# A change to a kernel

A Trainium2 kernel in Tile for eight cores. Each change is traced through the code before it is run; then its result is given, and at the end why.

## The inputs

From the reference program:

~~~python
kernel_name = 'mk_adj_ffn_d1_adj_r2_bdda69'
~~~

The reference program's inputs, by name, type and shape, before any split over the cores:

~~~text
x: bfloat16 [8192, 128]
adj: bfloat16 [8192, 8192]
L0_gnn_gcn_w: bfloat16 [128, 128]
L0_gnn_gcn_b: bfloat16 [128]
L0_gnn_ln_g: bfloat16 [128]
L0_gnn_ln_b: bfloat16 [128]
L0_gnn_w_in: bfloat16 [128, 512]
L0_gnn_conv_w: bfloat16 [256, 4]
L0_gnn_conv_b: bfloat16 [256]
L0_gnn_w_xp: bfloat16 [256, 40]
L0_gnn_w_dt: bfloat16 [8, 256]
L0_gnn_b_dt: bfloat16 [256]
L0_gnn_A_log: bfloat16 [256, 16]
L0_gnn_D_skip: bfloat16 [256]
L0_gnn_w_out: bfloat16 [256, 128]
L0_ffn_W_ih: bfloat16 [512, 128]
L0_ffn_W_hh: bfloat16 [512, 128]
L0_ffn_b_ih: bfloat16 [512]
L0_ffn_b_hh: bfloat16 [512]
L0_ffn_W_lin: bfloat16 [2, 128]
L0_ffn_b_lin: bfloat16 [2]
L0_ffn_fw_att: bfloat16 [1, 128]
L0_ffn_bw_att: bfloat16 [1, 128]
~~~

## The kernel

This version passes the check below.

~~~python
import numpy as np
import concourse.bass as bass
from concourse import masks, mybir
A = mybir.ActivationFunctionType
O = mybir.AluOpType
BF = mybir.dt.bfloat16
F32 = mybir.dt.float32
U32 = mybir.dt.uint32
G8 = [list(range(8))]
P = 128
NSEG = 4
NITER = 6
ADJ_BUFS = 3
ON_PE = [False] * 8 + [True] * 8
GATES = (0, 3, 1, 2)
EXP_LN = "natural_log_exp_and_others"
def input_shard_spec():
    return {}
class Stage:
    def __init__(self, work, after=(), done=None, lat=0.2, take=None, free=None, need=None, at=0.0):
        self.work, self.after, self.done, self.lat = work, after, done, lat
        self.take, self.free, self.need, self.at = take, free, need, at
class Planner:
    def __init__(self, start):
        self.free_at = {e: start for e in ("PE", "ACT", "DVE", "POOL", "SP", "DMA")}
        self.times = {}
        self.locked = {}
        self.streams = []
    def add(self, gen, prio, at=0.0):
        st = next(gen, None)
        if st is not None:
            self.streams.append([gen, prio, at, st])
    def start(self, e):
        gen, prio, at, st = e
        if any(k not in self.times for k in st.after):
            return None
        if (st.take and st.take in self.locked) or (st.need and st.need in self.locked):
            return None
        r = max([at, st.at] + [self.times[k] for k in st.after])
        return max(r, self.free_at[st.work[0][0]]), r
    def run(self):
        while self.streams:
            best = None
            for e in self.streams:
                t = self.start(e)
                if t is not None and (best is None or (t[0], e[1]) < best[0]):
                    best = ((t[0], e[1]), e, t[1])
            assert best is not None, [(e[1], e[3].after, e[3].take, e[3].need) for e in self.streams]
            _, e, r = best
            st = e[3]
            for eng, dur in st.work:
                b = max(self.free_at[eng], r)
                r = self.free_at[eng] = b + dur
                r += 0.2
            r += st.lat - 0.2
            e[2] = r
            if st.done:
                self.times[st.done] = r
            if st.take:
                self.locked[st.take] = True
            nxt = next(e[0], None)
            if st.free:
                self.locked.pop(st.free)
            if nxt is None:
                self.streams.remove(e)
            else:
                e[3] = nxt
class Kernel:
    def __init__(self, tc, ins, outs):
        self.tc, self.nc, self.ins, self.out = tc, tc.nc, ins, outs[0]
    def load_x(self, wp):
        nc = self.nc
        self.xl = wp.tile([P, 2, 2, 2, P], BF, name="xl")
        xv = self.ins["x"].rearrange("(h p r f) d -> p r h (f d)", h=2, p=P, r=8)
        for h in range(2):
            (nc.sync, nc.scalar)[h].dma_start(
                out=self.xl[:, h].rearrange("p b e d -> p (b e d)"),
                in_=xv[:, bass.ds(self.pid, 1), h].rearrange("p o f -> p (o f)"),
            )
        self.xo = wp.tile([P, NSEG, 2, P], BF, name="xo")
        self.ident = wp.tile([P, P], BF, name="ident")
        masks.make_identity(nc, self.ident[:])
        self.eps = wp.tile([P, 1], F32, name="eps")
        nc.gpsimd.memset(self.eps[:], 1e-5)
        nc.scalar.preload_act_table_set(EXP_LN)
        self.rows_in = wp.tile([16, P], BF, name="rows_in")
        nc.gpsimd.memset(self.rows_in[:], 0.0)
        self.ones_row = wp.tile([1, 512], BF, name="ones_row")
    def fetch(self, q, name, shape, src, dtype=BF):
        t = self.wp.tile(shape, dtype, name=name)
        q.dma_start(out=t[:] if len(src.shape) == len(shape) else t[:].rearrange("p a b -> p (a b)"), in_=src)
        return t
    def load_consts_early(self):
        nc, ins, get = self.nc, self.ins, self.fetch
        g = lambda k: ins["L0_gnn_" + k]
        f = lambda k: ins["L0_ffn_" + k]
        row = lambda ap: ap.unsqueeze(0)
        ac, po = nc.scalar, nc.gpsimd
        R = self.rows_in
        self.gcn_w = get(ac, "gcn_w", [P, P], g("gcn_w")[:, :])
        self.gcn_b = get(ac, "gcn_b", [1, P], row(g("gcn_b")[:]))
        ac.dma_start(out=R[0:1], in_=row(g("ln_g")[:]))
        ac.dma_start(out=R[1:2], in_=row(g("ln_b")[:]))
        ac.dma_start(out=R[2:4], in_=g("D_skip").rearrange("(m p) -> m p", p=P))
        ac.dma_start(out=R[4:5], in_=f("fw_att")[:, :])
        ac.dma_start(out=R[5:6], in_=f("bw_att")[:, :])
        ac.dma_start(out=R[6:8], in_=f("W_lin")[:, :])
        flat = g("A_log").rearrange("c n -> (c n)")
        for m in range(2):
            ac.dma_start(
                out=R[8 + 2 * m : 10 + 2 * m],
                in_=flat[bass.ds(self.pid * 256 + m * 2048, 256)].rearrange("(h l) -> h l", h=2),
            )
        self.w_in = get(po, "w_in", [P, 512], g("w_in")[:, :])
        self.cw = get(po, "cw", [1, 1024], row(g("conv_w")[:, :].rearrange("c k -> (c k)")))
        self.w_xp = get(po, "w_xp", [P, 2, 40], g("w_xp").rearrange("(m p) k -> p m k", p=P))
        self.w_dt = get(po, "w_dt", [8, 256], g("w_dt")[:, :])
        self.conv_row = get(po, "conv_row", [1, 256], row(g("conv_b")[:]))
        self.dt_row = get(po, "dt_row", [1, 256], row(g("b_dt")[:]))
    def load_consts_late(self):
        nc, ins, get = self.nc, self.ins, self.fetch
        g = lambda k: ins["L0_gnn_" + k]
        po = nc.gpsimd
        po.memset(self.ones_row[:], 1.0)
        oh = np.zeros((32, 4, 8, 16), np.float32)
        for t in range(4):
            for c in range(8):
                oh[8 * t + c, t, c, :] = 1.0
        tab = nc.inline_tensor(oh.reshape(32, 512), name="oh_tab")
        self.oh = get(po, "oh", [32, 4, P], tab[:, :])
        tab = nc.inline_tensor(
            np.ascontiguousarray(oh.reshape(32, 4, 128).transpose(2, 1, 0)).reshape(128, 128), name="ohT_tab"
        )
        self.ohT = get(po, "ohT", [P, 4, 32], tab[:, :])
        self.w_out = get(po, "w_out", [P, 2, P], g("w_out").rearrange("(m p) d -> p m d", p=P))
    def load_consts_last(self):
        nc, ins, get = self.nc, self.ins, self.fetch
        f = lambda k: ins["L0_ffn_" + k]
        row = lambda ap: ap.unsqueeze(0)
        po = nc.gpsimd
        xv = ins["x"].rearrange("(s r j p) d -> s p r j d", s=NSEG, r=8, j=2)
        for s in range(NSEG):
            yield Stage([("POOL", 0.7), ("DMA", 0.4)])
            po.dma_start(
                out=self.xo[:, s],
                in_=xv[s][:, bass.ds(self.gpid, 1)].rearrange("p r j d -> p (r j) d"),
            )
        yield Stage([("POOL", 0.7), ("DMA", 0.8)])
        self.wih = get(po, "wih", [P, 4, P], f("W_ih").rearrange("(g p) d -> p g d", p=P))
        yield Stage([("POOL", 0.7), ("DMA", 0.8)])
        self.whh = get(po, "whh", [P, 4, P], f("W_hh").rearrange("(g p) d -> p g d", p=P))
        yield Stage([("POOL", 1.0)])
        self.lb2 = self.wp.tile([2, 512], BF, name="lb2")
        po.dma_start(out=self.lb2[0:1], in_=row(f("b_ih")[:]))
        po.dma_start(out=self.lb2[1:2], in_=row(f("b_hh")[:]))
        yield Stage([("POOL", 1.0)], lat=3.0, done="last")
        self.blin = get(po, "blin", [P, 2], row(f("b_lin")[:]).to_broadcast([P, 2]))
        n = np.arange(32)
        before = (n[None, None, :] < (np.arange(4)[None, :] * 8 + np.arange(8)[:, None])[:, :, None]).astype(np.float32)
        tab = nc.inline_tensor(before.reshape(8, 128), name="before_tab")
        self.before = get(po, "before", [P, 4, 32], tab[bass.ds(self.gpid, 1), :].to_broadcast([P, P]), F32)
    def prep_vectors(self, wp, pp):
        nc = self.nc
        ps = pp.tile([P, 8, P], BF, name="tp")
        nc.tensor.transpose(ps[:, 0, 0:16], self.rows_in[:], self.ident[0:16, 0:16])
        self.vec = wp.tile([P, 16], F32, name="vec")
        nc.scalar.activation(self.vec[:], ps[:, 0, 0:16], A.Copy)
        place = dict(ln_g=(0, 1), ln_b=(1, 1), D=(2, 2), fw=(4, 1), bw=(5, 1), W0=(6, 1), W1=(7, 1), alog=(8, 4))
        self.v = {k: self.vec[:, a : a + w] for k, (a, w) in place.items()}
    def prep_weights(self, wp, pp):
        nc = self.nc
        w_xp = self.w_xp
        self.wk = wp.tile([P, 4, 256], BF, name="wk")
        for h in range(2):
            cs = pp.tile([P, 512], F32, name="rep")
            nc.tensor.matmul(
                cs[:], self.ones_row[:, 0:P], self.cw[:, h * 512 : h * 512 + 512], start=True, stop=True
            )
            nc.vector.tensor_mul(
                self.wk[:, :, h * P : h * P + P],
                self.w_in[:, h * P : h * P + P].unsqueeze(1).to_broadcast([P, 4, P]),
                cs[:].rearrange("p (c k) -> p k c", k=4),
            )
        ps = pp.tile([P, 8, P], BF, name="tp")
        for m in range(2):
            nc.tensor.transpose(ps[0:8, m], w_xp[:, m, 0:8], self.ident[:])
        xpT = wp.tile([8, 2, P], BF, name="xpT")
        nc.vector.tensor_copy(xpT[:], ps[0:8, 0:2])
        self.wc = wp.tile([P, 2, 256], BF, name="wc")
        pw = pp.tile([P, 512], F32, name="misc", bufs=1)
        for m in range(2):
            nc.tensor.matmul(pw[:, m * 256 : m * 256 + 256], xpT[:, m], self.w_dt[:], start=True, stop=True)
        nc.vector.tensor_copy(self.wc[:].rearrange("p m c -> p (m c)"), pw[:])
        self.Aneg = wp.tile([P, 4], F32, name="Aneg")
        nc.scalar.activation(self.Aneg[:], self.v["alog"], A.Exp)
        nc.vector.tensor_scalar(self.Aneg[:], self.Aneg[:], -1.0, None, O.mult)
    def prep_lstm(self, wp, pp):
        nc = self.nc
        self.wihT = wp.tile([P, 4, P], BF, name="wihT")
        self.whhT = wp.tile([P, 4, P], BF, name="whhT")
        for key, dst in (("wih", self.wihT), ("whh", self.whhT)):
            yield Stage([("PE", 0.25), ("ACT", 0.5)], after=["last"])
            src = getattr(self, key)
            ps = pp.tile([P, 8, P], BF, name="tp")
            for k in range(4):
                nc.tensor.transpose(ps[:, k], src[:, GATES[k]], self.ident[:])
            nc.scalar.activation(dst[:], ps[:, 0:4], A.Copy)
        yield Stage([("POOL", 1.0)])
        e = nc.gpsimd
        self.ones2 = wp.tile([2, 512], BF, name="ones2")
        e.memset(self.ones2[:], 1.0)
        self.thr = wp.tile([P, 1], F32, name="thr")
        e.tensor_sub(self.thr[:], self.blin[:, 0:1], self.blin[:, 1:2])
        self.fmb = wp.tile([P, 1], F32, name="fmb")
        e.tensor_sub(self.fmb[:], self.v["fw"], self.v["bw"])
        nfw = wp.tile([P, 1], F32, name="nfw")
        e.tensor_scalar(nfw[:], self.v["fw"], -1.0, None, O.mult)
        self.diag = {}
        for key, sc in (("2", 2.0), ("nfw", nfw[:]), ("fmb", self.fmb[:])):
            yield Stage([("POOL", 0.65)])
            t = wp.tile([P, P], BF, name="diag" + key)
            e.tensor_scalar(t[:], self.ident[:], sc, None, O.mult)
            self.diag[key] = t
        yield Stage([("POOL", 0.9)])
        self.W1c = wp.tile([P, P], BF, name="W1c")
        e.tensor_copy(self.W1c[:], self.v["W1"].to_broadcast([P, P]))
        self.W0c = wp.tile([P, P], BF, name="W0c")
        e.tensor_scalar(self.W0c[:], self.v["W0"].to_broadcast([P, P]), -1.0, None, O.mult)
    def rstd(self, out, var):
        nc = self.nc
        nc.scalar.activation(out, var, A.Ln, bias=self.eps[:])
        nc.scalar.activation(out, out, A.Exp, scale=-0.5)
    def norm_x(self, sp, dst):
        nc, tc = self.nc, self.tc
        xl = self.xl[:].rearrange("p h b e d -> p (h b e) d")
        dv = dst[:].rearrange("p h (r b) e d -> p h r (b e d)", r=8)
        mine = sp.tile([P, 8, P], BF, name="xn_mine", bufs=1)
        mv = sp.tile([P, 8, 2], F32, name="mv", bufs=1)
        rs = sp.tile([P, 8], F32, name="rs8", bufs=1)
        with tc.collective(replica_groups=G8, shared_outs=[dst[:]], sems=1) as cc:
            (r,) = cc.sems
            n = 0
            for h in range(2):
                sl = slice(4 * h, 4 * h + 4)
                for i in range(4 * h, 4 * h + 4):
                    st = sp.tile([P, 6], F32, name="st", bufs=4)
                    nc.vector.bn_stats(st[:], xl[:, i])
                    nc.vector.bn_aggr(mv[:, i], st[:])
                self.rstd(rs[:, sl], mv[:, sl, 1])
            for h in range(2):
                sl = slice(4 * h, 4 * h + 4)
                for i in range(4 * h, 4 * h + 4):
                    (nc.gpsimd if i % 4 == 3 else nc.vector).tensor_scalar(
                        mine[:, i], xl[:, i], mv[:, i, 0:1], rs[:, i : i + 1], O.subtract, O.mult
                    )
                n += cc.remote_dma_broadcast_einops(
                    dv[:, h], mine[:, sl].rearrange("p i d -> p (i d)"), remote_sem=r, repeat="R p f -> S p R f"
                )
            cc.wait_inc(r, n, acquire=[dst[:]])
    def load_adj(self, n):
        nc = self.nc
        s, j, h = n // 4, n // 2 % 2, n % 2
        cols = slice(h * 4096, h * 4096 + 4096)
        raw = self.pools["adj"].tile([P, 4096], BF, name="raw")
        if ON_PE[n]:
            av = self.ins["adj"].rearrange("(s r j p) k -> s j r p k", s=NSEG, r=8, j=2)
            nc.sync.dma_start(
                out=raw[:], in_=av[s][j][bass.ds(self.pid, 1), :, cols].rearrange("r p k -> (r p) k")
            )
        else:
            av = self.ins["adj"].rearrange("(s r j g p) k -> s j r p g k", s=NSEG, r=8, j=2, g=4)
            for a in range(4):
                lo = h * 4096 + a * 1024
                nc.sync.dma_start(
                    out=raw[32 * a : 32 * a + 32].rearrange("p (g k) -> p g k", g=4),
                    in_=av[s][j][bass.ds(self.pid, 1), :, :, lo : lo + 1024].rearrange("r p g k -> (r p) g k"),
                )
        self.raws[n] = raw
    def adj_loads(self):
        for n in range(ADJ_BUFS, 16):
            yield Stage(
                [("SP", 0.4 if ON_PE[n] else 1.6), ("DMA", 3.18)], after=["flip%d" % (n - ADJ_BUFS)],
                done="raw%d" % n, lat=2.2,
            )
            self.load_adj(n)
    def adj_flips(self):
        nc = self.nc
        unit = 0
        for n in range(16):
            after = ["raw%d" % n] + (["used%d" % (n - 3)] if n >= 3 else [])
            if ON_PE[n]:
                for i in range(4):
                    if unit >= 2:
                        after.append("unit%d" % (unit - 2))
                    on_dve = self.plan.free_at["DVE"] + 1.0 < self.plan.free_at["ACT"]
                    yield Stage(
                        [("PE", 0.5), ("DVE", 0.65) if on_dve else ("ACT", 0.95)], after=after, done="unit%d" % unit
                    )
                    if i == 0:
                        raw = self.raws.pop(n)
                        aT = self.aTs[n] = self.pools["adjT"].tile([P, 4096], BF, name="aT")
                        rv = raw[:].rearrange("p (k b e) -> p b e k", b=16, e=2)
                    ps = self.pools["psum"].tile([P, 8, P], BF, name="tp")
                    for k in range(8):
                        nc.tensor.transpose(ps[:, k], rv[:, i * 4 + k // 2, k % 2], self.ident[:])
                    dst, src = aT[:, i * 1024 : i * 1024 + 1024], ps[:].rearrange("p k r -> p (k r)")
                    if on_dve:
                        nc.vector.tensor_copy(dst, src)
                    else:
                        nc.scalar.activation(dst, src, A.Copy)
                    self.plan.times["aT%d.%d" % (n, i)] = self.plan.times["unit%d" % unit]
                    unit += 1
            else:
                for i in range(2):
                    yield Stage([("DVE", 1.2)], after=after, done="half%d.%d" % (n, i))
                    if i == 0:
                        raw = self.raws.pop(n)
                        aT = self.aTs[n] = self.pools["adjT"].tile([P, 4096], BF, name="aT")
                    sl = slice(i * 2048, i * 2048 + 2048)
                    nc.vector.transpose(
                        out=aT[:, sl].bitcast(U32).rearrange("p (q r) -> p q r", r=32),
                        in_=raw[:, sl].bitcast(U32).rearrange("p (g c b) -> p g b c", g=2, c=32),
                    )
                for i in range(4):
                    self.plan.times["aT%d.%d" % (n, i)] = self.plan.times["half%d.1" % n]
            self.plan.times["flip%d" % n] = self.plan.times["aT%d.3" % n]
    def adj_products(self):
        nc = self.nc
        for n in range(16):
            blk, h = n // 2, n % 2
            for i in range(4):
                last = h == 1 and i == 3
                yield Stage(
                    [("PE", 0.55)] + ([("ACT", 0.25)] if last else []), after=["aT%d.%d" % (n, i), "xn"],
                    done="agg%d" % blk if last else "used%d" % n if i == 3 else None,
                )
                aT = self.aTs[n]
                if h + i == 0:
                    agg = self.pools["psum"].tile([P, P], F32, name="agg", bufs=1)
                for k in range(8):
                    b, e = i * 4 + k // 2, k % 2
                    if ON_PE[n]:
                        moving = aT[:, (2 * b + e) * P : (2 * b + e) * P + P]
                    else:
                        moving = aT[:].rearrange("p (g b r e) -> p b e g r", g=4, b=16, r=32)[:, b, e]
                    nc.tensor.matmul(
                        agg[:], self.xn[:, h, b, e], moving, start=h + i + k == 0, stop=last and k == 7
                    )
                if last:
                    aggT = self.pools["work"].tile([P, P], BF, name="aggT", bufs=4)
                    nc.scalar.activation(aggT[:], agg[:], A.Copy)
                    self.plan.times["used%d" % n] = self.plan.times["agg%d" % blk]
                    self.plan.add(self.rows(blk, aggT), 3)
    def rows(self, b, aggT):
        nc = self.nc
        sp, pp = self.pools["work"], self.pools["psum"]
        s, j = b // 2, b % 2
        if j == 0:
            self.hT[s] = self.pools["seg"].tile([P, 4 + 256], BF, name="hT")
        hT = self.hT[s]
        yield Stage([("PE", 0.15), ("ACT", 0.25)], after=["agg%d" % b], need="misc")
        hp = pp.tile([P, 512], F32, name="misc", bufs=1)
        nc.tensor.matmul(hp[:, 0:P], aggT[:], self.gcn_w[:], start=True, stop=False)
        nc.tensor.matmul(hp[:, 0:P], self.ones_row[:, 0:P], self.gcn_b[:], start=False, stop=True)
        hr = sp.tile([P, P], F32, name="hr", bufs=3)
        nc.scalar.activation(hr[:], hp[:, 0:P], A.Relu)
        yield Stage([("DVE", 0.5)])
        st = sp.tile([P, 6], F32, name="st", bufs=4)
        mv = sp.tile([P, 2], F32, name="mv1", bufs=3)
        nc.vector.bn_stats(st[:], hr[:])
        nc.vector.bn_aggr(mv[:], st[:])
        yield Stage([("ACT", 0.45)])
        rs = sp.tile([P, 1], F32, name="rs1", bufs=3)
        self.rstd(rs[:], mv[:, 1:2])
        yield Stage([("DVE", 0.3)])
        hn = sp.tile([P, P], BF, name="hn", bufs=3)
        nc.vector.tensor_scalar(hn[:], hr[:], mv[:, 0:1], rs[:], O.subtract, O.mult)
        yield Stage([("PE", 0.1), ("ACT", 0.4)], done="hT%d" % b)
        ps = pp.tile([P, 8, P], BF, name="tp")
        nc.tensor.transpose(ps[:, 0], hn[:], self.ident[:])
        nc.scalar.activation(
            hT[:, 4 + j * P : 4 + j * P + P], ps[:, 0], A.Identity, bias=self.v["ln_b"], scale=self.v["ln_g"]
        )
        if j == 1:
            self.plan.add(self.front(s), 2)
    def front(self, s):
        nc, tc = self.nc, self.tc
        sp, pp, seg = self.pools["work"], self.pools["psum"], self.pools["seg"]
        yield Stage(
            [("POOL", 1.0)], after=["hT%d" % (2 * s), "hT%d" % (2 * s + 1)], lat=1.8, take="front"
        )
        hT = self.hT.pop(s)
        edge = seg.tile([P, 9, 4], BF, name="edge")
        if s == 0:
            nc.vector.memset(edge[:, 0], 0.0)
        else:
            nc.gpsimd.tensor_copy(edge[:, 0], self.last_edge[:, 8])
        with tc.collective(replica_groups=G8, shared_outs=[edge[:, 1:9]], sems=1) as cc:
            (r,) = cc.sems
            n = cc.remote_dma_broadcast_einops(
                edge[:, 1:9], hT[:, 256:260], remote_sem=r, repeat="R p c -> S p R c"
            )
            cc.wait_inc(r, n, acquire=[edge[:, 1:9]])
        yield Stage([("POOL", 0.2)])
        nc.gpsimd.tensor_copy(hT[:, 0:4], edge[:, bass.ds(self.gpid, 1)].rearrange("p o c -> p (o c)"))
        self.last_edge = edge
        yield Stage([("PE", 1.5), ("ACT", 3.6)])
        sz = seg.tile([P, 2, 256], BF, name="sz")
        u = sp.tile([P, 2, 256], BF, name="u")
        flat = lambda t: t[:].rearrange("p m t -> p (m t)")
        zp = pp.tile([P, 512], F32, name="fr")
        for m in range(2):
            nc.tensor.matmul(
                zp[:, m * 256 : m * 256 + 256],
                self.w_in[:, 256 + m * P : 256 + m * P + P],
                hT[:, 4:260],
                start=True,
                stop=True,
            )
        xc = pp.tile([P, 512], F32, name="fr")
        for m in range(2):
            o = xc[:, m * 256 : m * 256 + 256]
            for k in range(4):
                nc.tensor.matmul(o, self.wk[:, k, m * P : m * P + P], hT[:, 1 + k : 257 + k], start=k == 0, stop=False)
            nc.tensor.matmul(o, self.conv_row[:, m * P : m * P + P], self.ones_row[:, 0:256], start=False, stop=True)
        nc.scalar.activation(flat(sz), zp[:], A.Silu)
        nc.scalar.activation(flat(u), xc[:], A.Silu)
        nc.scalar.preload_act_table_set(EXP_LN)
        yield Stage([("PE", 0.9), ("DVE", 0.65), ("ACT", 0.3)])
        dp = pp.tile([P, 512], F32, name="fr")
        for m in range(2):
            o = dp[:, m * 256 : m * 256 + 256]
            for k in range(2):
                nc.tensor.matmul(o, self.wc[:, k, m * P : m * P + P], u[:, k], start=k == 0, stop=False)
            nc.tensor.matmul(o, self.dt_row[:, m * P : m * P + P], self.ones_row[:, 0:256], start=False, stop=True)
        bc = pp.tile([P, 512], F32, name="fr")
        for k in range(2):
            nc.tensor.matmul(bc[0:32, 0:256], self.w_xp[:, k, 8:40], u[:, k], start=k == 0, stop=k == 1)
        sf = sp.tile([P, 512], F32, name="sf", bufs=1)
        nc.vector.tensor_scalar(sf[:], dp[:], 30.0, None, O.min)
        bcs = sp.tile([32, 256], BF, name="bcs")
        nc.scalar.activation(bcs[:], bc[0:32, 0:256], A.Copy)
        yield Stage([("ACT", 1.1)])
        nc.scalar.activation(sf[:], sf[:], A.Exp)
        nc.scalar.activation(sf[:], sf[:], A.Ln, bias=1.0)
        yield Stage([("DVE", 1.2)])
        dd = sp.tile([P, 2, 2, 256], BF, name="dd")
        half = lambda t: t[:].rearrange("p (m t) -> p m t", m=2)
        nc.vector.tensor_tensor(dd[:, :, 0], half(sf), half(dp), O.max)
        nc.vector.tensor_mul(dd[:, :, 1], dd[:, :, 0], u[:])
        yield Stage([("POOL", 1.2), ("DMA", 1.1)], lat=2.2, done="sent%d" % s, free="front")
        uds = seg.tile([P, 2, 256], BF, name="uds")
        rx = self.pools["dram"].tile([32, 2, 8, 256], BF, name="rx")
        bca = self.pools["dram"].tile([32, 8, 256], BF, name="bca")
        with tc.collective(replica_groups=G8, shared_outs=[rx[:], bca[:]], sems=1) as cc:
            (sem,) = cc.sems
            n = 0
            for m in range(2):
                n += cc.remote_dma_broadcast_einops(
                    rx[m * 16 : m * 16 + 16], dd[:, m], remote_sem=sem, rearrange="R (S q) v t -> S q v R t"
                )
            n += cc.remote_dma_broadcast_einops(bca[:], bcs[:], remote_sem=sem, repeat="R p t -> S p R t")
            cc.wait_inc(sem, n, acquire=[rx[:], bca[:]])
        self.ready[s] = (rx, bca, sz, uds)
        self.plan.add(self.scan_loads(s), 1)
        yield Stage([("DVE", 0.8)], done="uds%d" % s)
        for m in range(2):
            nc.vector.scalar_tensor_tensor(
                uds[:, m], u[:, m], self.v["D"][:, m : m + 1], sz[:, m], O.mult, O.mult
            )
    def scan_loads(self, s):
        nc = self.nc
        rx, bca, _, _ = self.ready[s]
        sp = self.pools["scan"]
        T = 2048
        old = ["scan%d.1" % (4 * s - 5)] if s >= 2 else []
        yield Stage([("SP", 0.4), ("DMA", 0.4)], after=["sent%d" % s] + old, done="dt%d" % s, lat=2.2)
        dt = sp.tile([32, T], BF, name="dt")
        nc.sync.dma_start(out=dt[:], in_=rx[:, 0].rearrange("c r t -> c (r t)"))
        rep = {}
        self.reps[s] = (dt, rep)
        self.plan.add(self.dtu_loads(s), 1)
        for key, lo in (("B", 0), ("C", 16)):
            yield Stage([("SP", 0.6), ("DMA", 1.6)], after=["sent%d" % s] + old, done="%s%d" % (key, s), lat=2.2)
            rep[key] = sp.tile([P, T], BF, name=key + "rep")
            nc.sync.dma_start(
                out=rep[key][:],
                in_=bca[lo : lo + 16].rearrange("n r t -> n (r t)").unsqueeze(0).to_broadcast([8, 16, T]),
            )
    def dtu_loads(self, s):
        rx = self.ready[s][0]
        for t in range(4):
            i = 4 * s + t
            after = ["sent%d" % s] + (["scan%d.1" % (i - 2)] if i >= 2 else [])
            yield Stage([("SP", 0.6), ("DMA", 1.6)], after=after, done="dtu%d" % i, lat=2.2)
            dtu = self.pools["scan"].tile([P, 2048], BF, name="dtu")
            self.nc.sync.dma_start(
                out=dtu[:],
                in_=rx[8 * t : 8 * t + 8, 1].rearrange("c r t -> c (r t)").unsqueeze(1).to_broadcast([8, 16, 2048]),
            )
            self.dtus[i] = dtu
    def decays(self):
        nc = self.nc
        for i in range(4 * NSEG):
            s, t = i // 4, i % 4
            for half in range(2):
                after = ["dt%d" % s] + (["scan%d.1" % (i - 2)] if i >= 2 else [])
                yield Stage([("PE", 0.45), ("ACT", 1.15)], after=after, done="dA%d.%d" % (i, half))
                dt = self.reps[s][0]
                if half == 0:
                    dA = self.dAs[i] = self.pools["scan"].tile([P, 2048], F32, name="dA")
                for c in range(2 * half, 2 * half + 2):
                    ps = self.pools["psum"].tile([P, 512], F32, name="rep")
                    nc.tensor.matmul(ps[:], self.oh[:, t], dt[:, c * 512 : c * 512 + 512], start=True, stop=True)
                    nc.scalar.activation(dA[:, c * 512 : c * 512 + 512], ps[:], A.Exp, scale=self.Aneg[:, t : t + 1])
    def inputs(self):
        for k in range(8 * NSEG):
            i, c = k // 2, k % 2
            after = ["dtu%d" % i, "B%d" % (i // 4)] + (["scan%d.%d" % ((k - 2) // 2, k % 2)] if k >= 2 else [])
            yield Stage([("DVE", 0.61)], after=after, done="mul%d.%d" % (i, c))
            dtu, B = self.dtus[i], self.reps[i // 4][1]["B"]
            sl = slice(c * 1024, c * 1024 + 1024)
            self.nc.vector.tensor_mul(dtu[:, sl], dtu[:, sl], B[:, sl])
    def scans(self):
        nc = self.nc
        sp = self.pools["scan"]
        for i in range(4 * NSEG):
            s, t = i // 4, i % 4
            for c in range(2):
                after = ["mul%d.%d" % (i, c), "dA%d.%d" % (i, c), "C%d" % s]
                if s and t >= 2:
                    after.append("sum%d" % (s - 1))
                yield Stage([("DVE", 2.22)], after=after, done="scan%d.%d" % (i, c))
                if c == 0:
                    h = sp.tile([P, 2048], BF, name="h")
                    hc = sp.tile([P, 2048], BF, name="hc", bufs=6)
                    self.chs.setdefault(s, []).append(hc)
                sl = slice(c * 1024, c * 1024 + 1024)
                init = h[:, 1023:1024] if c else (0.0 if s == 0 else self.state[:, t : t + 1])
                nc.vector.tensor_tensor_scan(
                    h[:, sl], self.dAs[i][:, sl], self.dtus[i][:, sl], init, O.mult, O.add
                )
                self.plan.add(self.outputs(i, c, h, hc), 1)
    def outputs(self, i, c, h, hc):
        nc = self.nc
        s, t = i // 4, i % 4
        on_dve = self.plan.free_at["POOL"] > self.plan.free_at["DVE"] + 3.0
        yield Stage(
            [("DVE", 0.62)] if on_dve else [("POOL", 2.15)], after=["scan%d.%d" % (i, c)], done="hc%d.%d" % (i, c)
        )
        sl = slice(c * 1024, c * 1024 + 1024)
        eng = nc.vector if on_dve else nc.gpsimd
        if c == 1 and s < NSEG - 1:
            eng.tensor_copy(self.state[:, t : t + 1], h[:, 2047:2048])
        eng.tensor_mul(hc[:, sl], h[:, sl], self.reps[s][1]["C"][:, sl])
        if t == 3 and c == 1:
            self.plan.add(self.back(s), 2 if s == NSEG - 1 else 4)
    def back(self, s):
        nc, tc = self.nc, self.tc
        sp, pp, seg = self.pools["work"], self.pools["psum"], self.pools["seg"]
        _, _, sz, uds = self.ready.pop(s)
        ch = self.chs.pop(s)
        hcs = ["hc%d.%d" % (4 * s + t, c) for t in range(4) for c in range(2)]
        yield Stage([("PE", 1.9), ("ACT", 0.6)], after=hcs + ["uds%d" % s], done="sum%d" % s, need="misc")
        yp = pp.tile([P, 512], F32, name="misc", bufs=1)
        for b in range(16):
            for t in range(4):
                nc.tensor.matmul(
                    yp[:, b * 32 : b * 32 + 32], ch[t][:, b * P : b * P + P], self.ohT[:, t], start=t == 0, stop=t == 3
                )
        ys = sp.tile([P, 8, 2, 32], BF, name="ys")
        nc.scalar.activation(ys[:].rearrange("p r j c -> p (r j c)"), yp[:], A.Copy)
        yield Stage([("POOL", 1.0), ("DMA", 0.4)], lat=2.2)
        yT = sp.tile([P, 8, 2, 32], BF, name="yT")
        with tc.collective(replica_groups=G8, shared_outs=[yT[:]], sems=1) as cc:
            (sem,) = cc.sems
            n = cc.remote_dma_broadcast_einops(
                yT[:].rearrange("p r j c -> p r (j c)"),
                ys[:].rearrange("p r j c -> p r (j c)"),
                remote_sem=sem,
                rearrange="R p S f -> S p R f",
            )
            cc.wait_inc(sem, n, acquire=[yT[:]])
        yield Stage([("POOL", 1.2)])
        tmp = sp.tile([P, 2, 2, P], BF, name="tmp", bufs=1)
        for m in range(2):
            for j in range(2):
                nc.gpsimd.tensor_copy(
                    tmp[:, m, j].rearrange("p (r q) -> p r q", r=8), yT[:, :, j, m * 16 : m * 16 + 16]
                )
        yield Stage([("PE", 0.25), ("DVE", 0.9)])
        ps = pp.tile([P, 8, P], BF, name="tp")
        for m in range(2):
            for j in range(2):
                nc.tensor.transpose(ps[:, m * 2 + j], tmp[:, m, j], self.ident[:])
        y2 = sp.tile([P, 2, 256], BF, name="y2")
        yv = ps[:, 0:4].rearrange("p (m j) t -> p m (j t)", m=2)
        nc.vector.tensor_mul(y2[:], yv, sz[:])
        nc.vector.tensor_add(y2[:], y2[:], uds[:])
        yield Stage([("PE", 0.5), ("DVE", 0.7)], take="misc")
        both = sp.tile([P, 2, 2, P], BF, name="both")
        x2 = pp.tile([P, 512], F32, name="misc", bufs=1)
        mv = sp.tile([P, 2, 2], F32, name="mv2")
        rs = sp.tile([P, 2], F32, name="rs2")
        for j in range(2):
            xj = x2[:, j * P : j * P + P]
            for m in range(2):
                nc.tensor.matmul(xj, y2[:, m, j * P : j * P + P], self.w_out[:, m], start=m == 0, stop=False)
            nc.tensor.matmul(xj, self.ident[:], self.xo[:, s, j], start=False, stop=True)
            st = sp.tile([P, 6], F32, name="st", bufs=4)
            nc.vector.bn_stats(st[:], xj)
            nc.vector.bn_aggr(mv[:, j], st[:])
        yield Stage([("ACT", 0.8)])
        self.rstd(rs[:], mv[:, :, 1])
        nc.scalar.activation(both[:, 0], x2[:, 0:256].rearrange("p (j d) -> p j d", j=2), A.Copy)
        yield Stage([("DVE", 0.6)], free="misc")
        for j in range(2):
            nc.vector.tensor_scalar(
                both[:, 1, j], x2[:, j * P : j * P + P], mv[:, j, 0:1], rs[:, j : j + 1], O.subtract, O.mult
            )
        yield Stage([("PE", 0.25), ("DVE", 0.6)])
        ps = pp.tile([P, 8, P], BF, name="tp")
        for j in range(2):
            for v in range(2):
                nc.tensor.transpose(ps[:, v * 2 + j], both[:, v, j], self.ident[:])
        snd = self.xT[:, s]
        nc.vector.tensor_copy(snd.rearrange("p v t -> p (v t)"), ps[:, 0:4].rearrange("p a t -> p (a t)"))
        yield Stage([("POOL", 1.0), ("DMA", 0.8)])
        dst = self.x2all[:, :, s * 2048 : s * 2048 + 2048].rearrange("p v (r t) -> p v r t", r=8)
        with tc.collective(replica_groups=G8, shared_outs=[dst], sems=1) as cc:
            (sem,) = cc.sems
            n = cc.remote_dma_broadcast_einops(dst, snd, remote_sem=sem, repeat="R p v t -> S p v R t")
            cc.wait_inc(sem, n, acquire=[dst])
    def lstm(self, lp, pp):
        nc, tc = self.nc, self.tc
        G = pp.tile([P, 2, 4, 512], F32, name="G", bufs=1)
        hold = [None, None]
        delta = [None, None]
        bnd = [None, None]
        last_E = [None, None]
        for it in range(NITER):
            E = lp.tile([P, 40, 2], F32, name="E", bufs=2)
            nc.gpsimd.memset(E[:, 0:1], 0.0)
            for hf in range(2):
                two = lambda ap: ap.rearrange("p (s t) -> p s t", s=2)
                for g in range(4):
                    o = two(G[:, hf, g])
                    if it == 0:
                        nc.tensor.matmul(o, self.wihT[:, g], self.xT[:, 2 * hf : 2 * hf + 2, 1], start=True, stop=False)
                        nc.tensor.matmul(
                            G[:, hf, g], self.lb2[:, GATES[g] * P : GATES[g] * P + P], self.ones2[:], start=False, stop=True
                        )
                    else:
                        nc.tensor.matmul(
                            o, self.whhT[:, g], delta[hf][:, :, 0:256], start=False, stop=True, skip_group_check=True
                        )
                io = lp.tile([P, 2, 512], BF, name="io")
                sf = lp.tile([P, 512], F32, name="sf")
                tg = lp.tile([P, 512], BF, name="tg")
                nc.scalar.activation(tg[:], G[:, hf, 3], A.Tanh)
                nc.scalar.activation(io[:], G[:, hf, 0:2], A.Sigmoid)
                nc.scalar.activation(sf[:], G[:, hf, 2], A.Sigmoid)
                nc.vector.tensor_mul(tg[:], tg[:], io[:, 0])
                c = lp.tile([P, 2, 256], F32, name="c")
                for k in range(2):
                    sl = slice(k * 256, k * 256 + 256)
                    init = bnd[hf][:, k, 1:2] if it else 0.0
                    nc.vector.tensor_tensor_scan(c[:, k], sf[:, sl], tg[:, sl], init, O.mult, O.add)
                th = lp.tile([P, 2, 256], BF, name="th")
                nc.scalar.activation(th[:], c[:], A.Tanh)
                H = lp.tile([P, 2, 256], BF, name="H%d" % hf)
                nc.vector.tensor_mul(H[:], th[:], two(io[:, 1]))
                D = lp.tile([P, 2, 257], BF, name="D%d" % hf)
                if it:
                    nc.vector.tensor_sub(D[:, :, 1:257], H[:], hold[hf][:])
                else:
                    nc.vector.tensor_copy(D[:, :, 1:257], H[:])
                hold[hf] = H
                delta[hf] = D
                snd = lp.tile([P, 2, 2], F32, name="snd%d" % hf)
                nc.gpsimd.tensor_copy(snd[:, :, 0:1], H[:, :, 255:256])
                nc.gpsimd.tensor_copy(snd[:, :, 1:2], c[:, :, 255:256])
                dst = E[:, 1 + hf * 16 : 17 + hf * 16].rearrange("p (s r) v -> p s r v", s=2)
                with tc.collective(replica_groups=G8, shared_outs=[dst], sems=1) as cc:
                    (sem,) = cc.sems
                    n = cc.remote_dma_broadcast_einops(dst, snd[:], remote_sem=sem, repeat="R p s v -> S p s R v")
                    cc.wait_inc(sem, n, acquire=[dst])
                old = bnd[hf]
                bnd[hf] = lp.tile([P, 2, 2], F32, name="bnd%d" % hf)
                nc.vector.tensor_copy(
                    bnd[hf][:],
                    E[:, bass.ds(self.vpid + 16 * hf, 16)].rearrange("p (s r) v -> p s r v", s=2)[:, :, 0],
                )
                if it:
                    nc.vector.tensor_sub(D[:, :, 0:1], bnd[hf][:, :, 0:1], old[:, :, 0:1])
                else:
                    nc.vector.tensor_copy(D[:, :, 0:1], bnd[hf][:, :, 0:1])
        self.H = hold
        self.D = delta
    def attention(self, lp, pp):
        nc, tc = self.nc, self.tc
        w = lp.tile([P, 4, 256], BF, name="w", bufs=1)
        inc = lp.tile([P, 4, 256], BF, name="inc", bufs=1)
        tot = lp.tile([P, 4], F32, name="tot", bufs=1)
        one = lp.tile([P, 256], BF, name="one", bufs=1)
        nc.gpsimd.memset(one[:], 1.0)
        for hf in range(2):
            H = self.H[hf]
            ps = pp.tile([P, 2, 256], F32, name="lg", bufs=2)
            nc.tensor.matmul(ps[:], self.W1c[:], H[:], start=True, stop=False)
            nc.tensor.matmul(ps[:], self.W0c[:], H[:], start=False, stop=True)
            nc.vector.scalar_tensor_tensor(w[:, 2 * hf : 2 * hf + 2], ps[:], self.thr[:], H[:], O.is_gt, O.mult)
            for k in range(2):
                s = 2 * hf + k
                nc.vector.tensor_tensor_scan(inc[:, s], one[:], w[:, s], 0.0, O.mult, O.add)
        nc.vector.reduce_sum(tot[:], w[:], axis=mybir.AxisListType.X)
        tots = lp.tile([P, 4, 8], F32, name="tots", bufs=1)
        with tc.collective(replica_groups=G8, shared_outs=[tots[:]], sems=1) as cc:
            (sem,) = cc.sems
            n = cc.remote_dma_broadcast_einops(tots[:], tot[:], remote_sem=sem, repeat="R p s -> S p s R")
            cc.wait_inc(sem, n, acquire=[tots[:]])
        tv = tots[:].rearrange("p s r -> p (s r)")
        m8 = lp.tile([P, 4, 32], F32, name="m8", bufs=1)
        nc.vector.tensor_mul(m8[:], tv.unsqueeze(1).to_broadcast([P, 4, 32]), self.before[:])
        off = lp.tile([P, 4], F32, name="off", bufs=1)
        al = lp.tile([P, 1], F32, name="al", bufs=1)
        nc.vector.reduce_sum(off[:], m8[:], axis=mybir.AxisListType.X)
        nc.vector.reduce_sum(al[:], tv, axis=mybir.AxisListType.X)
        nc.vector.tensor_mul(al[:], al[:], self.v["bw"])
        nc.vector.tensor_scalar(off[:], off[:], self.fmb[:], al[:], O.mult, O.add)
        cb = lp.tile([P, 4, P], BF, name="cb", bufs=1)
        nc.vector.tensor_copy(cb[:], off[:].unsqueeze(2).to_broadcast([P, 4, P]))
        po = pp.tile([P, 4, 2, P], F32, name="po", bufs=1)
        res = lp.tile([P, 4, 2, P], BF, name="res", bufs=1)
        for s in range(4):
            H = self.H[s // 2][:, s % 2]
            for j in range(2):
                for i, (l, r) in enumerate(
                    (
                        (self.xT[:, s, 0], self.ident),
                        (H, self.diag["2"]),
                        (w[:, s], self.diag["nfw"]),
                        (inc[:, s], self.diag["fmb"]),
                    )
                ):
                    nc.tensor.matmul(po[:, s, j], l.rearrange("p (t j) -> p j t", j=2)[:, j], r[:], start=i == 0, stop=False)
                nc.tensor.matmul(po[:, s, j], cb[:, s], self.ident[:], start=False, stop=True)
        nc.vector.tensor_copy(res[:, 0:2], po[:, 0:2])
        nc.scalar.activation(res[:, 2:4], po[:, 2:4], A.Copy)
        fin = lp.tile([P, 4, 8, 2 * P], BF, name="fin", bufs=1)
        with tc.collective(replica_groups=G8, shared_outs=[fin[:]], sems=1) as cc:
            (sem,) = cc.sems
            n = cc.remote_dma_broadcast_einops(
                fin[:], res[:].rearrange("p s j d -> p s (j d)"), remote_sem=sem, repeat="R p s f -> S p s R f"
            )
            cc.wait_inc(sem, n, acquire=[fin[:]])
        nc.sync.dma_start(
            out=self.out.rearrange("(s r p j) d -> p (s r) (j d)", s=4, r=8, j=2),
            in_=fin[:].rearrange("p s r f -> p (s r) f"),
        )
    def prep(self, wp, pp):
        yield Stage([("PE", 0.1), ("ACT", 0.1)], at=26.0)
        self.prep_vectors(wp, pp)
        yield Stage([("PE", 1.0), ("DVE", 2.2), ("ACT", 0.1)], at=28.0)
        self.prep_weights(wp, pp)
    def pipeline(self, wp, pp):
        plan = self.plan = Planner(18.0)
        plan.free_at["DMA"] = 27.6
        plan.free_at["POOL"] = 21.0
        plan.times["xn"] = 28.0
        for n in range(ADJ_BUFS):
            plan.times["raw%d" % n] = (18.0, 21.0, 26.0)[n]
        self.load_consts_late()
        plan.add(self.prep(wp, pp), 2)
        plan.add(self.adj_loads(), 6)
        plan.add(self.adj_flips(), 6)
        plan.add(self.adj_products(), 5)
        plan.add(self.decays(), 1)
        plan.add(self.inputs(), 0)
        plan.add(self.scans(), 1)
        plan.add(self.load_consts_last(), 9)
        plan.add(self.prep_lstm(wp, pp), 9)
        plan.run()
    def run(self):
        nc, tc = self.nc, self.tc
        self.pid = nc.partition_id()
        self.vpid = self.gpid = self.pid
        self.aTs = {}
        self.raws, self.hT, self.ready, self.reps, self.dtus, self.dAs, self.chs = {}, {}, {}, {}, {}, {}, {}
        with tc.sbuf_pool(name="w", bufs=1) as wp, tc.tile_pool(name="keep", bufs=1, space=bass.MemoryType.DRAM) as kp:
            self.x2all = kp.tile([P, 2, 8192], BF, name="x2all")
            self.xT = wp.tile([P, NSEG, 2, 256], BF, name="xT")
            self.state = wp.tile([P, 4], F32, name="state")
            with (
                tc.sbuf_pool(name="xn", bufs=1) as xp,
                tc.sbuf_pool(name="adj", bufs=ADJ_BUFS) as ap,
                tc.sbuf_pool(name="adjT", bufs=3) as atp,
                tc.sbuf_pool(name="work", bufs=2) as sp,
                tc.sbuf_pool(name="seg", bufs=4) as seg,
                tc.sbuf_pool(name="scan", bufs=2) as scp,
                tc.tile_pool(name="dram", bufs=2, space=bass.MemoryType.DRAM) as dp,
                tc.psum_pool(name="ps", bufs=2) as pp,
                tc.manual_schedule(),
            ):
                self.pools = dict(adj=ap, adjT=atp, work=sp, seg=seg, scan=scp, dram=dp, psum=pp)
                self.xn = xp.tile([P, 2, 16, 2, P], BF, name="xn")
                self.wp = wp
                self.load_x(wp)
                self.load_consts_early()
                for n in range(ADJ_BUFS):
                    self.load_adj(n)
                self.norm_x(sp, self.xn)
                self.pipeline(wp, pp)
            with tc.sbuf_pool(name="lstm", bufs=2) as lp:
                with tc.psum_pool(name="ps2", bufs=1) as pp, tc.manual_schedule():
                    self.lstm(lp, pp)
                with tc.psum_pool(name="ps3", bufs=1) as pp:
                    self.attention(lp, pp)
def kernel(tc, ins, outs):
    Kernel(tc, ins, outs).run()
~~~

## The check

Each version is built for the chip and then run in the instruction-level simulator with its race detector on. The run must end, and the outputs must be finite and agree with the reference within bounds. A version can fail by a data race, a semaphore race, a deadlock, NaN or inf, wrong values, a read of memory that it has not written, or a refusal by the build. The simulator fills memory that was never written with NaN and refuses most reads of bytes that still belong to an earlier tile. Tile gives a tile its slot at its first write; tiles of one tag take their slots in the order in which the code first writes them, while other ready work may be reordered; a deadlock over slots is found when the kernel is built.

## Change 1, to the kernel above

~~~diff
--- before.py
+++ after.py
@@ -26,12 +26,12 @@
         self.times = {}
         self.locked = {}
         self.streams = []
-    def add(self, gen, prio, at=0.0):
+    def add(self, gen, prio, chained=True):
         st = next(gen, None)
         if st is not None:
-            self.streams.append([gen, prio, at, st])
+            self.streams.append([gen, prio, 0.0, st, chained])
     def start(self, e):
-        gen, prio, at, st = e
+        gen, prio, at, st, _ = e
         if any(k not in self.times for k in st.after):
             return None
         if (st.take and st.take in self.locked) or (st.need and st.need in self.locked):
@@ -53,7 +53,8 @@
                 r = self.free_at[eng] = b + dur
                 r += 0.2
             r += st.lat - 0.2
-            e[2] = r
+            if e[4]:
+                e[2] = r
             if st.done:
                 self.times[st.done] = r
             if st.take:
@@ -462,7 +463,7 @@
             n += cc.remote_dma_broadcast_einops(bca[:], bcs[:], remote_sem=sem, repeat="R p t -> S p R t")
             cc.wait_inc(sem, n, acquire=[rx[:], bca[:]])
         self.ready[s] = (rx, bca, sz, uds)
-        self.plan.add(self.scan_loads(s), 1)
+        self.plan.add(self.scan_loads(s), 1, False)
         yield Stage([("DVE", 0.8)], done="uds%d" % s)
         for m in range(2):
             nc.vector.scalar_tensor_tensor(
@@ -479,7 +480,7 @@
         nc.sync.dma_start(out=dt[:], in_=rx[:, 0].rearrange("c r t -> c (r t)"))
         rep = {}
         self.reps[s] = (dt, rep)
-        self.plan.add(self.dtu_loads(s), 1)
+        self.plan.add(self.dtu_loads(s), 1, False)
         for key, lo in (("B", 0), ("C", 16)):
             yield Stage([("SP", 0.6), ("DMA", 1.6)], after=["sent%d" % s] + old, done="%s%d" % (key, s), lat=2.2)
             rep[key] = sp.tile([P, T], BF, name=key + "rep")
@@ -772,12 +773,12 @@
             plan.times["raw%d" % n] = (18.0, 21.0, 26.0)[n]
         self.load_consts_late()
         plan.add(self.prep(wp, pp), 2)
-        plan.add(self.adj_loads(), 6)
-        plan.add(self.adj_flips(), 6)
-        plan.add(self.adj_products(), 5)
-        plan.add(self.decays(), 1)
-        plan.add(self.inputs(), 0)
-        plan.add(self.scans(), 1)
+        plan.add(self.adj_loads(), 6, False)
+        plan.add(self.adj_flips(), 6, False)
+        plan.add(self.adj_products(), 5, False)
+        plan.add(self.decays(), 1, False)
+        plan.add(self.inputs(), 0, False)
+        plan.add(self.scans(), 1, False)
         plan.add(self.load_consts_last(), 9)
         plan.add(self.prep_lstm(wp, pp), 9)
         plan.run()
~~~

### Trace

1. The hunks in order.
- `Planner.add`: the parameter `at` becomes `chained=True`. The stream record becomes `[gen, prio, 0.0, st, chained]`.
- `start`: unpacks five fields.
- `run`: `e[2] = r` only under `if e[4]`.
- `front`: `scan_loads(s)` is added with `False`. This touches tags dt, Brep and Crep (scan pool, `bufs=2`).
- `scan_loads`: `dtu_loads(s)` is added with `False`; tag dtu, 2 slots.
- `pipeline`: adj_loads (raw, 3 slots), adj_flips (aT 3, PSUM tp 2), adj_products (agg 1), decays (dA 2, PSUM rep 2), inputs (dtu in place) and scans (h 2, hc 6) become unchained.
- No shape, index, semaphore or engine operand changes.

2. The record layout. `run` reads `e[3]`, `e[1]` and `e[0]`, and writes `e[3] = nxt`. Positions 0 to 3 are unchanged and position 4 is new. Does any caller pass a third positional number that would now mean `chained`? `rows` is added with 3, `front` with 2, `outputs` with 1, `back` with 2 or 4, `prep` with 2, and the last two with 9. None passes a time. `Stage(..., at=26.0)` is read through `st.at`, which survives.

3. What the planner gives up. `start` returns None while any key of `st.after` is missing from `self.times`, and that line stays. A stream's stages still come one at a time from its generator. Only the lower bound "previous stage's end plus latency" disappears, so the emitted program is another order that obeys every `after`, `take` and `need`. Data dependencies between emitted instructions get their semaphores from that order. The danger is a pair that was ordered only by the estimate: a read emitted before its intended write, or a slot claimed while its old tile has reads yet to come.

4. Adjacency. Load n=3 has `after=["flip0"]`, so raw slot 0 is claimed after its last transpose is emitted; n=15 waits for flip12. In flips, n=3 needs `used0` and n=15 needs `used12`, so the three aT slots turn over after the matmuls. On the PE path (n=8 to 15) each unit fills one tp tile and evacuates it inside the same stage. `agg` has one slot: its first matmul is at `h + i == 0` and its ACT copy is in the stage with `last`, and only then does the same generator take the next block. Closed.

5. Decays. i=0 and 1 need `dt0` only. i=2 needs `scan0.1`, i=15 needs `scan13.1`, so a dA slot is reused after its last scan reader. Each half makes two rep tiles, 2 KiB each, written by one matmul and read by one Exp inside the stage. Two halves can now be chosen close together because `start` looks only at PE's free time; tag order and the ACT queue still follow emission. Closed.

6. Inputs and scans. Mul k=2 needs `scan0.0`; k=31 needs `scan14.1`. Scan (0,0) needs `mul0.0`, `dA0.0` and `C0`. For c=1 the initial value `h[:, 1023:1024]` was written by the preceding scan of the same generator, emitted before it, and both are on VectorE; the Trainium skill says a same-engine read-after-write there needs a semaphore, and the tracked h dependency supplies it. Closed.

7. `state` has no key. Does `scan4.0`, reading `self.state[:, 0:1]`, still come after `outputs(0, 1)` writes it? Between them lie scans 1, 2 and 3, six stages of 2.22, or 13.3 us of planned VectorE time plus multiplies. `outputs` costs 2.15 on GpSimd, or goes to VectorE when GpSimd is more than 3.0 behind. For t=2 and 3, `sum(s-1)` requires all of the previous segment's hc stages. For t=0 and 1 only the estimate orders them, with a margin of over 10 us that removing a 0.2 chain gap barely dents. Closed by that margin, not by a key.

8. h has 2 slots. `scan2.0` writes the slot that `outputs(0, 1)` reads, with no key for hc0.1. Unchained, a scan may start at VectorE's free time instead of 0.2 later. Can it starve a VectorE output? `mul(k+2)` becomes possible after scan k, and the scan behind it waits for that multiply's end plus 0.2, while the pending output can begin at VectorE's free time, so it is picked in that gap. Scans (1,0) and (1,1) also lie between. Closed on these costs.

9. Loads, the largest move. For s=3, `old` is `scan7.1`. Formerly dt, B and C followed each other by 2.2 or more latency each. Now they start near r, r+0.4 and r+1.0 on SP. dt and Brep: their readers, decays and multiplies of segment 1, are necessarily emitted before `scan7.1`. Closed. Crep is different: `outputs(7, 1)` reads `self.reps[1][1]["C"]`, and it has no key here. If GpSimd is over 1.0 behind, the C load can be emitted before that multiply.

10. Following that case: does it make a cycle? The load on SP then waits for the old Crep's release, which depends on the GpSimd or VectorE multiply. That multiply needs h (scan 7, already emitted) and the old C (landed long before), and hc slot 1, freed under `sum0`. None of these needs a later SP instruction. SP stalls and then proceeds; the later dtu loads wait behind it, and the multiply waits on none of them. The release covers all accessors, so the write cannot overtake the read. No cycle in the printed lines.

11. dtu. dtu i=2 needs `scan0.1`, i=15 needs `scan13.1`. Streams for segments s and s+1 coexist: dtu 4 needs `scan2.1` and dtu 3 needs `scan1.1`, emitted earlier, with the older stream first in the list on ties. `rx, bca` come from `self.ready[s]`, set on the line before the add; `back` pops it only once `outputs(4s+3, 1)` has added it. Loads issue sooner, which ends their reads of rx and bca earlier if anything.

12. Weighing. No certain fault appears. The riskiest new access is the early Crep load of step 9; the dependency of the old tile's release on all its readers closes it, with no wait returning to SP. The remaining risk is a slot deadlock at build. The forecast is a pass.

Verdict before the run: it passes the check (chance of passing: 70 in 100).

### Result

The version deadlocked.

~~~text
concourse.bass_interp.DeadlockException: Deadlock detected!
Tile hr_1679 (needed by I-1680, InstActivation from kernel.py::367) is waiting for a slot of tag 'hr' (without tag= or offset=, a tile's tag is its name) of pool 'work' (bufs=3); all of that tag's slots are held by hr_1225, hr_1415, hr_984.
Tile rep_1699 (needed by I-1700, InstMatmult from kernel.py::515) is waiting for a slot of tag 'rep' (without tag= or offset=, a tile's tag is its name) of pool 'ps' (bufs=2); all of that tag's slots are held by rep_1690, rep_1693.
Tile dtu_1743 (needed by I-1744, InstDMACopy from kernel.py::498) is waiting for a slot of tag 'dtu' (without tag= or offset=, a tile's tag is its name) of pool 'scan' (bufs=2); all of that tag's slots are held by dtu_1492, dtu_1696.
If the tiles on a line above must be live at the same time, raise bufs= for their tag or give some of them another tag.
Core 0, ins I-1692, InstActivation from kernel.py::516 deadlocked waiting for instruction I-1680, InstActivation from kernel.py::367 to start in instruction I-1692
Core 0, ins I-1695, InstActivation from kernel.py::516 deadlocked waiting for instruction I-1692, InstActivation from kernel.py::516 to start in instruction I-1695
Core 0, ins I-1701, InstActivation from kernel.py::516 deadlocked waiting for instruction I-1700, InstMatmult from kernel.py::515 to complete in instruction I-1701
Core 0, ins I-1701, InstActivation from kernel.py::516 deadlocked waiting for instruction I-1695, InstActivation from kernel.py::516 to start in instruction I-1701
Core 0, ins I-1703, InstMatmult from kernel.py::515 deadlocked waiting for instruction I-1700, InstMatmult from kernel.py::515 to start in instruction I-1703
Core 0, ins I-1704, InstActivation from kernel.py::516 deadlocked waiting for instruction I-1703, InstMatmult from kernel.py::515 to complete in instruction I-1704
[cut]
~~~

## Trying a fix

The message, cut at its end, has `hr_1679` waiting while `hr_984`, `hr_1225` and `hr_1415` hold all three slots. ACT instructions from line 516, likely the decay `Exp`, stand behind I-1680, likely the `Relu`. With `scans` and `inputs` added as `False`, two multiplies and two scans follow each other on VectorE with no gap; priorities 0 and 1 win every tie, so the readers of `hr` in `rows`, priority 3, are postponed. Products still start rows, and a fourth `Relu` precedes the first tile's readers: it waits for them, they stand behind scans, and the scans need the `Exp`. The slots need keys, since only estimated gaps guarded them. Keys keep the change whole. The same slip is mended for `aggT`, `h` and `Crep`; the `h` keys also order `state`.

~~~diff
--- before.py
+++ after.py
@@ -333,5 +333,6 @@
                 last = h == 1 and i == 3
                 yield Stage(
-                    [("PE", 0.55)] + ([("ACT", 0.25)] if last else []), after=["aT%d.%d" % (n, i), "xn"],
+                    [("PE", 0.55)] + ([("ACT", 0.25)] if last else []),
+                    after=["aT%d.%d" % (n, i), "xn"] + (["hT%d" % (blk - 4)] if last and blk >= 4 else []),
                     done="agg%d" % blk if last else "used%d" % n if i == 3 else None,
                 )
@@ -360,5 +361,6 @@
             self.hT[s] = self.pools["seg"].tile([P, 4 + 256], BF, name="hT")
         hT = self.hT[s]
-        yield Stage([("PE", 0.15), ("ACT", 0.25)], after=["agg%d" % b], need="misc")
+        old = ["hT%d" % (b - 3)] if b >= 3 else []
+        yield Stage([("PE", 0.15), ("ACT", 0.25)], after=["agg%d" % b] + old, need="misc")
         hp = pp.tile([P, 512], F32, name="misc", bufs=1)
         nc.tensor.matmul(hp[:, 0:P], aggT[:], self.gcn_w[:], start=True, stop=False)
@@ -450,5 +452,6 @@
         nc.vector.tensor_tensor(dd[:, :, 0], half(sf), half(dp), O.max)
         nc.vector.tensor_mul(dd[:, :, 1], dd[:, :, 0], u[:])
-        yield Stage([("POOL", 1.2), ("DMA", 1.1)], lat=2.2, done="sent%d" % s, free="front")
+        old = ["dtu%d" % (4 * s - 5)] if s >= 2 else []
+        yield Stage([("POOL", 1.2), ("DMA", 1.1)], after=old, lat=2.2, done="sent%d" % s, free="front")
         uds = seg.tile([P, 2, 256], BF, name="uds")
         rx = self.pools["dram"].tile([32, 2, 8, 256], BF, name="rx")
@@ -483,4 +486,6 @@
         self.plan.add(self.dtu_loads(s), 1, False)
         for key, lo in (("B", 0), ("C", 16)):
+            if key == "C" and s >= 2:
+                old = old + ["hc%d.%d" % (4 * (s - 2) + t, c) for t in range(4) for c in range(2)]
             yield Stage([("SP", 0.6), ("DMA", 1.6)], after=["sent%d" % s] + old, done="%s%d" % (key, s), lat=2.2)
             rep[key] = sp.tile([P, T], BF, name=key + "rep")
@@ -532,4 +537,6 @@
                 if s and t >= 2:
                     after.append("sum%d" % (s - 1))
+                if i >= 2:
+                    after += ["hc%d.0" % (i - 2), "hc%d.1" % (i - 2)]
                 yield Stage([("DVE", 2.22)], after=after, done="scan%d.%d" % (i, c))
                 if c == 0:
~~~

Row b now starts after `hT` of b-3, so at most three `hr` tiles have readers still to be emitted. The keys for `aggT`, `h` and `Crep` place each reused slot's last reader before its next write. Every added key belongs to earlier work, and no cycle of keys appears; tile sizes and counts stay. The risk is a further slot pair, such as `tmp` or `u`, that still rests on estimated times, or a stage held behind a lock. That weighs less than the closed cycle. Chance of passing: 77 in 100.

The patched version passed the check.

The run confirms that the keys close the slot deadlock for the check; the patched version was not run on a chip. The patch cures the fault and keeps every unchained stream. It gives up some freedom of order, such as the early `Crep` load. Only the keys on `rows` bear directly on the printed `hr` wait; those for `aggT`, `h`, `Crep`, `rx` and `bca` were not tested alone. `tmp`, with `bufs=1`, still has no key between segments.

## Why change 1 failed

The rule is Tile's: tiles of one tag get their slots in the order of their first writes, and a slot comes free only after all accessors of its old tile. With the order fixed by `tc.manual_schedule()`, a writer emitted before an accessor of the old tile that its own engine's later work holds up therefore closes a cycle when no other slot of the tag can come free. Before the change, `e[2] = r` ran for every stream, so scans and multiplies were ready 0.2 after their own previous stage, and a priority-3 stage could take VectorE's free instant. That estimate, and no key, protected `hr`.

On a chip. The build stops while the instructions are being ordered, so no program exists and nothing reaches a chip.

The trace in hindsight. No step followed the stages of `rows`; step 2 gives only its priority. Step 4 stopped at the `agg` copy, though that stage runs `self.plan.add(self.rows(blk, aggT), 3)`; step 3 had named the danger of a slot claimed while reads are yet to come. `bufs=3` on `hr`, with no key between blocks b and b+3, was printed.

Step 8 assumed a gap before each scan ("picked in that gap"). On the printed costs it can vanish. Take mul(k+2), mul(k+3), scan k+2, scan k+3: mul(k+4) is ready during scan k+3, and mul(k+5) 0.2 after it, inside mul(k+4)'s 0.61. With dtu and dA on time, VectorE has no gap for other streams. Removing the chain delay was thus a change of priority, not a small shift of time, and step 7's "barely dents" shares that error.

Step 12 named a slot deadlock only as residual risk and ranked the early Crep load as the riskiest access. Step 10 followed the operands of the late multiply, but not the work that may stand ahead of it in its engine's queue. That load had no key for its old tile's last reader, and the patched version adds one, but the printed message names no Crep tile and no run tested that key alone.

To carry over. When a planner that fixes instruction order loses a readiness delay, look for streams that now lose every tie, and check each tag they write in one stage and read in a later one: unless the tag has a slot for every tile, reuse of a slot should come after emission of the old tile's last reader, by a key or a lock of its own, by the order inside one generator, or by keys that already imply it.
